# A change to a kernel

A Trainium2 kernel in Tile. Each change is traced through the code before it is run; then its result is given, and at the end why.

## The inputs

From the reference program:

~~~python
kernel_name = 'mk_seq_postln_d1_jaxref_r4_8a79c0'
~~~

The reference program's inputs, by name, type and shape:

~~~text
L0_attn_hidden_states: float32 [8, 1024, 256]
L0_attn_w_in: float32 [1024, 256]
L0_attn_w_conv: float32 [512, 1, 4]
L0_attn_w_xproj: float32 [96, 512]
L0_attn_w_dt: float32 [512, 64]
L0_attn_b_dt: float32 [512]
L0_attn_A_log: float32 [512, 16]
L0_attn_D: float32 [512]
L0_attn_w_out: float32 [256, 512]
L0_ffn_W_qkv: float32 [256, 768]
L0_ffn_b_qkv: float32 [768]
L0_ffn_W_gate: float32 [256, 8]
L0_ffn_b_gate: float32 [8]
L0_ffn_W_experts: float32 [8, 256, 256]
L0_ffn_b_experts: float32 [8, 256]
~~~

## The kernel

This version passes the check below.

~~~python
from contextlib import ExitStack
import concourse.bass as bass
import concourse.tile as tile
from concourse import mybir
from concourse._compat import with_exitstack
from concourse.masks import make_identity
F32 = mybir.dt.float32
F32R = mybir.dt.float32r
AF = mybir.ActivationFunctionType
ALU = mybir.AluOpType
AX = mybir.AxisListType
PSUM = bass.MemoryType.PSUM
DRAM = bass.MemoryType.DRAM
P = 128
H = 256
DIN = 512
NS = 16
R = 64
KC = 4
CH = DIN // P
HK = H // P
LT = 512
NH = 16
HD = 16
NE = 8
EPS = 1e-5
def step(gen):
    if gen is not None:
        next(gen, None)
def drain(gen):
    if gen is not None:
        for _ in gen:
            pass
SLOTS = """
ph1 e10 ph2 e11 ph3 e12 - e13
po0 po1 po2 po3 - pc0 pc1 e14
- e15 - yt0 yt1 pr0 pr1 pg
- q0 v0 q1 - pc2 pc3 v1
- px0 px1 e0 q2 pd0 pd1 -
- q3 gt e1 - pd2 pd3 e2
- e3 bi0 e4 bi1 pr2 pr3 e5
- e6 e7 - e8 - e9 ph0
""".split()
@with_exitstack
def scan_moe_layer(
    ctx, tc, outer, ident, x, x_t, w_in, w_conv, w_x, w_dt, b_dt, a_log, d_skip, w_out, sel,
    w_gate, b_gate, w_exp, b_exp, w_qkv, b_qk, acc, qk, v,
):
    nc = tc.nc
    NB, L, _ = x.shape
    NSTEP = L // LT
    TT = LT // P
    NM, NR, ND = 4, 4, 32
    ORDER = (0, 2, 1, 3)
    fw = outer.enter_context(tc.tile_pool(name="f_w", bufs=1))
    f1 = outer.enter_context(tc.tile_pool(name="f_1", bufs=1))
    f2 = outer.enter_context(tc.tile_pool(name="f_2", bufs=2))
    f4 = outer.enter_context(tc.tile_pool(name="f_4", bufs=4))
    e1 = ctx.enter_context(tc.tile_pool(name="s_e1", bufs=1))
    e2 = ctx.enter_context(tc.tile_pool(name="s_e2", bufs=2))
    wp = ctx.enter_context(tc.tile_pool(name="s_w", bufs=1))
    p1 = ctx.enter_context(tc.tile_pool(name="s_1", bufs=1))
    p2 = ctx.enter_context(tc.tile_pool(name="s_2", bufs=2))
    p5 = ctx.enter_context(tc.tile_pool(name="s_5", bufs=5))
    p6 = ctx.enter_context(tc.tile_pool(name="s_6", bufs=6))
    ps_a = ctx.enter_context(tc.tile_pool(name="s_psa", bufs=3, space=PSUM))
    ps_b = ctx.enter_context(tc.tile_pool(name="s_psb", bufs=1, space=PSUM))
    ps_m = ctx.enter_context(tc.tile_pool(name="s_psm", bufs=3, space=PSUM))
    ps_y = ctx.enter_context(tc.tile_pool(name="s_psy", bufs=1, space=PSUM))
    dp = ctx.enter_context(tc.tile_pool(name="s_dram", bufs=2, space=DRAM))
    steps = [(b, s) for b in range(NB) for s in range(NSTEP)]
    NSTEPS, QUADS = len(steps), CH * 4
    K = NSTEPS * QUADS
    work = [{} for _ in steps]
    quads = {}
    def load_x(i):
        b, s = steps[i]
        t = work[i]["xf"] = f2.tile([P, TT, H], F32, tag="xf", name=f"xf_{b}_{s}")
        nc.sync.dma_start(t, x[b, s * LT : (s + 1) * LT, :].rearrange("(t p) h -> p t h", p=P))
    def load_xt(i):
        b, s = steps[i]
        t = work[i]["xT"] = e1.tile([P, HK, LT], F32, tag="xT", name=f"xT_{b}_{s}")
        nc.sync.dma_start(t, x_t[b, :, s * LT : (s + 1) * LT].rearrange("(k p) t -> p k t", p=P))
    wi = e1.tile([P, HK, 2 * DIN], F32, name="wi")
    wir = w_in.rearrange("(k p) d -> p k d", p=P)
    load_xt(0)
    nc.sync.dma_start(wi[:, :, 0:DIN], wir[:, :, 0:DIN])
    wc = wp.tile([P, CH, NR], F32, name="wc")
    nc.sync.dma_start(wc, w_conv)
    sl = wp.tile([P, ND], F32, name="sl")
    nc.sync.dma_start(sl, sel)
    nc.sync.dma_start(wi[:, :, DIN:], wir[:, :, DIN:])
    wx = e1.tile([P, CH, R + 48], F32, name="wx")
    nc.vector.memset(wx, 0.0)
    wxr = w_x.rearrange("(c p) r -> p c r", p=P)
    nc.sync.dma_start(wx[:, :, 0 : R + NS], wxr[:, :, 0 : R + NS])
    nc.sync.dma_start(wx[:, :, R + 32 : R + 48], wxr[:, :, R + NS : R + 2 * NS])
    wd = e1.tile([R, DIN], F32, name="wd")
    nc.sync.dma_start(wd, w_dt)
    bd = wp.tile([P, CH], F32, name="bd")
    nc.sync.dma_start(bd, b_dt)
    dd = wp.tile([P, CH], F32, name="dd")
    nc.sync.dma_start(dd, d_skip)
    am = wp.tile([P, CH, 4, NR], F32, name="am")
    nc.sync.dma_start(am.rearrange("p c g r -> p (c g r)"), a_log)
    wo = fw.tile([P, CH, H], F32, name="wo")
    nc.sync.dma_start(wo, w_out.rearrange("(c p) h -> p c h", p=P))
    cw = e1.tile([P, CH, NR, ND], F32, name="cw")
    for c in range(CH):
        for r in range(NR):
            nc.vector.tensor_scalar_mul(cw[:, c, r, :], sl, wc[:, c, r : r + 1])
    amf = am.rearrange("p c g r -> p (c g r)")
    nc.scalar.activation(amf, amf, AF.Exp)
    nc.vector.tensor_scalar_mul(amf, amf, -1.0)
    dg = wp.tile([P, CH, P], F32, name="dg")
    for c in range(CH):
        nc.vector.tensor_scalar_mul(dg[:, c, :], ident, dd[:, c : c + 1])
    half = fw.tile([P, TT], F32, name="half")
    nc.gpsimd.memset(half, -0.5)
    zero = wp.tile([P, KC - 1], F32, name="zero")
    nc.gpsimd.memset(zero, 0.0)
    wg = fw.tile([P, HK, NE], F32, name="wg")
    nc.sync.dma_start(wg, w_gate.rearrange("(k p) e -> p k e", p=P))
    bg = fw.tile([1, NE], F32, name="bg")
    nc.sync.dma_start(bg, b_gate.unsqueeze(0))
    one = fw.tile([1, P], F32, name="one")
    nc.gpsimd.memset(one, 1.0)
    be = fw.tile([NE, H], F32, name="be")
    nc.sync.dma_start(be, b_exp)
    wr = fw.tile([P, HK, 3 * H], F32, name="wr")
    nc.sync.dma_start(wr, w_qkv.rearrange("(k p) f -> p k f", p=P))
    bqk = fw.tile([P, 2, HK], F32, name="bqk")
    nc.sync.dma_start(bqk, b_qk)
    lower = fw.tile([P, NE, NE], F32, name="lower")
    nc.gpsimd.memset(lower, 1.0)
    nc.gpsimd.affine_select(
        out=lower, in_=lower, compare_op=ALU.is_gt, fill=0.0, base=0,
        pattern=[[1, NE], [-1, NE]], channel_multiplier=0,
    )
    state = wp.tile([P, CH, 4, NR], F32, name="state")
    banks = [ps_m]
    def bank(name):
        return banks[0].tile([P, LT], F32, tag="mm", name=name)
    def project(name, i, col):
        pr = bank(name)
        for k in range(HK):
            nc.tensor.matmul(pr, wi[:, k, col : col + P], work[i]["xT"][:, k, :], start=(k == 0), stop=(k == HK - 1))
        return pr
    def load_taps(i, c):
        b, s = steps[i]
        t = work[i]["hx", c] = e2.tile([P, NR, LT], F32, tag="hx", name=f"hx_{i}_{c}")
        src = work[i]["hd", c].rearrange("(r d) t -> d r t", d=ND)
        for k in range(KC):
            nc.sync.dma_start(t[k::KC], src[:, :, s * LT + k : s * LT + k + LT])
    def unit_ph(i, c):
        b, s = steps[i]
        o = work[i]
        ph = project(f"ph_{i}_{c}", i, c * P)
        hd = work[i - 1]["hd", c] if s else dp.tile([P, KC - 1 + L], F32, tag=f"hd{c}", name=f"hd_{b}_{c}")
        o["hd", c] = hd
        hs = f4.tile([P, LT], F32, tag="st", name=f"hs_{i}_{c}")
        def read():
            nc.scalar.copy(hs, ph)
        def write():
            if s == 0:
                nc.sync.dma_start(hd[:, 0 : KC - 1], zero)
            nc.sync.dma_start(hd[:, KC - 1 + s * LT : KC - 1 + (s + 1) * LT], hs)
        yield 2, read
        yield 4, write
        if c < 2:
            yield 7, lambda: load_taps(i, c)
    def unit_pc(i, c):
        o = work[i]
        pc = o["pc", c] = bank(f"pc_{i}_{c}")
        hx = o.pop(("hx", c))
        for r in range(NR):
            nc.tensor.matmul(pc[ND * r : ND * r + ND, :], cw[:, c, r, :], hx[:, r, :], start=True, stop=True)
        if c < 2:
            yield 2, lambda: load_taps(i, c + 2)
        def read():
            for d in (c - 1, c):
                o["u", d] = p6.tile([P, LT], F32, tag="u", name=f"u_{i}_{d}")
                nc.scalar.activation(o["u", d], o.pop(("pc", d)), AF.Silu)
        if c % 2:
            yield 2, read
    def unit_px(i, j):
        o = work[i]
        if j == 0:
            o["px"] = bank(f"px_{i}")
        px = o["px"]
        for c in (2 * j, 2 * j + 1):
            nc.tensor.matmul(px[: R + 48, :], wx[:, c, :], o["u", c], start=(c == 0), stop=(c == CH - 1))
        def read():
            xd = o["xd"] = p2.tile([R + 48, LT], F32, tag="xd", name=f"xd_{i}")
            nc.scalar.copy(xd, px[: R + 48, :])
        def write():
            bc = o["bc"] = dp.tile([2, NS, LT], F32, tag="bc", name=f"bc_{i}")
            for a in range(2):
                nc.sync.dma_start(bc[a], o["xd"][R + 32 * a : R + 32 * a + NS, :])
        if j:
            yield 2, read
            yield 4, write
    def unit_pd(i, c):
        o = work[i]
        pd = o["pd", c] = bank(f"pd_{i}_{c}")
        nc.tensor.matmul(pd, wd[:, c * P : (c + 1) * P], o["xd"][0:R, :], start=True, stop=True)
        def read():
            for d in (c - 1, c):
                du = o["du", d] = p2.tile([P, 2, LT], F32, tag="du", name=f"du_{i}_{d}")
                nc.scalar.activation(du[:, 0, :], o.pop(("pd", d)), AF.Softplus, bias=bd[:, d : d + 1])
                nc.gpsimd.tensor_mul(du[:, 1, :], du[:, 0, :], o["u", d])
        def write(d):
            dl = o["dl", d] = dp.tile([P, 2, LT], F32, tag=f"dl{d}", name=f"dl_{i}_{d}")
            nc.sync.dma_start(dl, o.pop(("du", d)))
        if c % 2:
            yield 2, read
            yield 6, lambda: write(c - 1)
            yield 7, lambda: write(c)
    def unit_pr(i, c):
        o = work[i]
        o["pr", c] = project(f"pr_{i}_{c}", i, DIN + c * P)
        if c == 0:
            o["g"] = f2.tile([P, CH, LT], F32, tag="g", name=f"g_{i}")
        def read():
            for d in (c - 1, c):
                nc.scalar.activation(o["g"][:, d, :], o.pop(("pr", d)), AF.Silu)
        if c % 2:
            yield 2, read
    def unit_po(i, t):
        o = work[i]
        xt = o["xf"]
        if t == 0:
            for key, shape in (("mv", [P, TT, 2]), ("rs", [P, TT]), ("nm", [P, TT])):
                o[key] = f1.tile(shape, F32, tag=f"ln_{key}", name=f"{key}_s{i}")
        mv, rs, nm = o["mv"], o["rs"], o["nm"]
        po = bank(f"po_{i}_{t}")
        for c in range(CH):
            nc.tensor.matmul(
                po[:, 0:H], o["g"][:, c, t * P : (t + 1) * P], wo[:, c, :], start=(c == 0), stop=(c == CH - 1)
            )
        def read():
            nc.vector.tensor_add(xt[:, t, :], po[:, 0:H], xt[:, t, :])
            st = f2.tile([P, 6], F32, tag="ln_st", name=f"st_s{i}_{t}")
            nc.vector.bn_stats(st, xt[:, t, :])
            nc.vector.bn_aggr(mv[:, t, :], st)
        def scale():
            nc.gpsimd.tensor_scalar_add(rs, mv[:, :, 1], EPS)
            nc.gpsimd.tensor_tensor(rs, rs, half, ALU.pow)
            nc.gpsimd.tensor_mul(nm, mv[:, :, 0], rs)
            nc.gpsimd.tensor_scalar_mul(nm, nm, -1.0)
        def apply():
            for j in (t - 1, t):
                nc.scalar.activation(xt[:, j, :], xt[:, j, :], AF.Identity, bias=nm[:, j : j + 1], scale=rs[:, j : j + 1])
        yield 2, read
        if t == TT - 1:
            yield 2, scale
        if t % 2:
            yield 9 if t == 1 else 7, apply
    def unit_yt(i, k):
        b, s = steps[i]
        o = work[i]
        pt = bank(f"yt_{i}_{k}")
        for t in range(TT):
            nc.tensor.transpose(pt[:, t * P : (t + 1) * P], o["xf"][:, t, k * P : (k + 1) * P], ident)
        if k == 0:
            o["yT"] = f1.tile([P, HK, LT], F32, tag="yT", name=f"yT_{i}")
        def read():
            nc.scalar.copy(o["yT"][:, k, :], pt)
        yield 2, read
    def unit_q(i, n):
        b, s = steps[i]
        o = work[i]
        c, a = divmod(n, 2)
        pq = bank(f"pq_{i}_{n}")
        hi = f4.tile([P, LT], F32R, tag="st", name=f"hi_{i}_{n}")
        lo = f4.tile([P, LT], F32R, tag="st", name=f"lo_{i}_{n}")
        bias = bqk[:, a, c : c + 1]
        for k in range(HK):
            nc.tensor.matmul(
                pq, wr[:, k, a * H + c * P : a * H + (c + 1) * P], o["yT"][:, k, :], start=(k == 0), stop=(k == HK - 1)
            )
        def read():
            nc.scalar.activation(hi, pq, AF.Identity, bias=bias)
        def rest():
            nc.vector.scalar_tensor_tensor(lo, pq, bias, hi.bitcast(F32), ALU.add, ALU.subtract)
        def write():
            for j, t in ((0, hi), (1, lo)):
                nc.sync.dma_start(qk[b][c][a, :, j, s * LT : (s + 1) * LT], t.bitcast(F32))
        yield 2, read
        yield 3, rest
        yield 5, write
    def unit_v(i, t2):
        b, s = steps[i]
        o = work[i]
        pv = bank(f"pv_{i}_{t2}")
        for j in range(2):
            r = 2 * t2 + j
            for k in range(HK):
                nc.tensor.matmul(
                    pv[:, j * H : (j + 1) * H], o["yT"][:, k, r * P : (r + 1) * P], wr[:, k, 2 * H :],
                    start=(k == 0), stop=(k == HK - 1),
                )
        t = f4.tile([P, LT], F32, tag="st", name=f"v_{i}_{t2}")
        def write():
            rows = slice(s * LT + 2 * t2 * P, s * LT + 2 * (t2 + 1) * P)
            nc.sync.dma_start(
                v[b][rows, :].rearrange("(t p) h -> p t h", p=P), t.rearrange("p (t h) -> p t h", t=2)
            )
        yield 2, lambda: nc.scalar.copy(t, pv)
        yield 4, write
    def unit_pg(i, _):
        o = work[i]
        pg = bank(f"pg_{i}")[:, 0 : TT * NE].rearrange("p (t e) -> p t e", e=NE)
        for t in range(TT):
            for k in range(HK):
                nc.tensor.matmul(
                    pg[:, t, :], o["yT"][:, k, t * P : (t + 1) * P], wg[:, k, :], start=(k == 0), stop=False
                )
            nc.tensor.matmul(pg[:, t, :], one, bg, start=False, stop=True)
        full = [P, TT, NE, NE]
        lg = f1.tile([P, TT, NE], F32, tag="lg", name=f"lg_{i}")
        mx = f1.tile([P, TT], F32, tag="gmx", name=f"gmx_{i}")
        ex = f1.tile([P, TT, NE], F32, tag="gex", name=f"gex_{i}")
        sm = f1.tile([P, TT, 1], F32, tag="gsm", name=f"gsm_{i}")
        pairs = f1.tile([P, 2] + full[1:], F32, tag="gp", name=f"gp_{i}")
        gt, eq = pairs[:, 0], pairs[:, 1]
        rk = f1.tile([P, TT, NE], F32, tag="grk", name=f"grk_{i}")
        cb = o["cb"] = f1.tile([P, TT, NE], F32, tag="gcb", name=f"gcb_{i}")
        def logits():
            nc.vector.tensor_reduce(mx, pg, AX.X, ALU.max, negate=True)
            nc.scalar.copy(lg, pg)
        def compare():
            for t in range(TT):
                nc.scalar.activation(ex[:, t, :], pg[:, t, :], AF.Exp, bias=mx[:, t : t + 1], accum_out=sm[:, t, :])
            other = lg.unsqueeze(2).to_broadcast(full)
            own = pg.unsqueeze(3).to_broadcast(full)
            nc.vector.tensor_tensor(gt, other, own, ALU.is_gt)
            nc.vector.tensor_tensor(eq, other, own, ALU.is_equal)
        def ties():
            nc.vector.reciprocal(sm, sm)
            nc.gpsimd.tensor_mul(eq, eq, lower.unsqueeze(1).to_broadcast(full))
            nc.gpsimd.tensor_add(gt, gt, eq)
        def rank():
            nc.vector.tensor_reduce(rk, gt, AX.X, ALU.add)
        def chosen():
            nc.gpsimd.tensor_scalar(rk, rk, 1.5, None, ALU.is_lt)
            nc.gpsimd.tensor_mul(ex, ex, sm.to_broadcast([P, TT, NE]))
            nc.gpsimd.tensor_mul(cb, rk, ex)
        yield 2, logits
        yield 3, compare
        yield 4, ties
        yield 8, rank
        yield 9, chosen
    def unit_gt(i, _):
        o = work[i]
        pc = bank(f"pgt_{i}")
        for t in range(TT):
            nc.tensor.matmul(pc[:NE, t * P : (t + 1) * P], o["cb"][:, t, :], ident, start=True, stop=True)
        def read():
            o["cT"] = f1.tile([NE, LT], F32, tag="gp", name=f"gcT_{i}")
            nc.scalar.copy(o["cT"], pc[:NE, :])
        yield 2, read
    def unit_bi(i, t2):
        o = work[i]
        pe = bank(f"pbi_{i}_{t2}").rearrange("p (e f) -> p e f", e=2)
        for j in range(2):
            t = 2 * t2 + j
            nc.tensor.matmul(pe[:, j, :], o["cT"][:, t * P : (t + 1) * P], be, start=True, stop=True)
        xt = o["xf"][:, 2 * t2 : 2 * t2 + 2, :]
        yield 2, lambda: nc.vector.tensor_add(xt, pe, xt)
    weights = {}
    def load_experts(two):
        t = weights[two] = f2.tile([P, HK, 2, H], F32, tag="we", name=f"we_{two}")
        nc.sync.dma_start(t.rearrange("p k e f -> p (k e f)"), w_exp[two])
    def unit_e(i, n):
        b, s = steps[i]
        o = work[i]
        two, t = divmod(n, TT)
        xt = o["xf"]
        if t == 0:
            yield 1, lambda: load_experts((two + 1) % (NE // 2))
        pe = bank(f"pe_{i}_{n}")
        for k in range(HK):
            nc.tensor.matmul(
                pe, o["yT"][:, k, t * P : (t + 1) * P], weights[two][:, k].rearrange("p e f -> p (e f)"),
                start=(k == 0), stop=(k == HK - 1),
            )
        def read():
            for j in range(2):
                e = 2 * two + j
                nc.vector.scalar_tensor_tensor(
                    xt[:, t, :], pe[:, j * H : (j + 1) * H], o["cb"][:, t, e : e + 1], xt[:, t, :], ALU.mult, ALU.add
                )
        def write():
            nc.sync.dma_start(acc[b][s * LT : (s + 1) * LT, :].rearrange("(t p) h -> p t h", p=P), xt)
        yield 2, read
        if n == 2 * NE - 1:
            yield 4, write
    ahead = {"ph": unit_ph, "pc": unit_pc, "px": unit_px, "pd": unit_pd, "pr": unit_pr}
    behind = {
        "po": unit_po, "yt": unit_yt, "pg": unit_pg, "gt": unit_gt, "bi": unit_bi, "e": unit_e,
        "q": unit_q, "v": unit_v,
    }
    due = {}
    LOADS = ((42, 0, 0), (50, 0, 2), (50, 0, 1), (58, 0, 3), (56, 1, 0), (60, 1, 1), (0, 1, 2), (4, 1, 3))
    def readers(t):
        for read in due.pop(t, ()):
            read()
    def slot(t, last=False):
        i, j = divmod(t, len(SLOTS))
        if j == 56 and 0 < i + 2 < NSTEPS:
            load_xt(i + 2)
        if j == 40 and 0 <= i < NSTEPS:
            load_x(i)
        for at, a, g in LOADS:
            m = i + 1 if j > 8 else i
            if j == at and 0 < m < NSTEPS and i >= 0:
                load_bc(m, a, ORDER[g])
        if not last:
            readers(t)
        name = SLOTS[j].rstrip("0123456789")
        n = int(SLOTS[j][len(name) :] or 0)
        reads = ()
        if name in ahead:
            m = i + 2 if j >= 56 else i + 1
            if 0 <= m < NSTEPS:
                reads = ahead[name](m, n)
        elif name in behind:
            m = i - 2 if name == "e" and j < 24 else i - 1
            if 0 <= m < NSTEPS:
                reads = behind[name](m, n)
        for later, read in reads:
            due.setdefault(t + (later if not last else 0 if later < 4 else later - 2), []).append(read)
    def place(k):
        i, cj = divmod(k, QUADS)
        c, j = divmod(cj, 4)
        return i, c, ORDER[j], work[i]
    def copy_b(k):
        i, c, g, o = place(k)
        pb = quads["b", k] = ps_b.tile([P, LT], F32, tag="pb", name=f"pb_{k}")
        nc.scalar.copy(pb, o["bt", g])
    def load_bc(i, a, g):
        o = work[i]
        tag = ("bt", "ct")[a]
        t = o[tag, g] = p1.tile([P, LT], F32, tag=f"{tag}{g}", name=f"{tag}_{i}_{g}")
        rows = o["bc"][a, g :: 4, :].unsqueeze(0).to_broadcast([ND, NM, LT])
        nc.sync.dma_start(t, rows)
    def load_chunk(i, c):
        t = work[i]["ex", c] = p2.tile([P, NR, 2, LT], F32, tag="ex", name=f"ex_{i}_{c}")
        src = work[i].pop(("dl", c)).rearrange("(r d) a t -> d r (a t)", d=ND)
        for m in range(NM):
            nc.sync.dma_start(t[m::NM].rearrange("d r a t -> d r (a t)"), src)
    def exp(n):
        k, r = divmod(n, NR)
        if k >= K:
            return
        i, c, g, o = place(k)
        da = quads[k, r] = ps_a.tile([P, LT], F32, tag="da", name=f"da_{n}")
        nc.scalar.activation(da, o["ex", c][:, r, 0, :], AF.Exp, scale=am[:, c, g, r : r + 1])
    def times_b(k):
        if k >= K:
            return
        i, c, g, o = place(k)
        t = quads[k] = p5.tile([P, NR, LT], F32, tag="dz", name=f"dz_{k}")
        full = [P, NR, LT]
        if g < 2:
            nc.vector.tensor_mul(t, o["ex", c][:, :, 1, :], quads.pop(("b", k)).unsqueeze(1).to_broadcast(full))
        else:
            nc.gpsimd.tensor_mul(t, o["ex", c][:, :, 1, :], o["bt", g].unsqueeze(1).to_broadcast(full))
    def times_c(k):
        i, c, g, o = place(k)
        t = quads[k]
        nc.gpsimd.tensor_mul(t, t, o["ct", g].unsqueeze(1).to_broadcast([P, NR, LT]))
    def sum_states(k):
        i, c, g, o = place(k)
        if g == ORDER[0]:
            y = o["y"] = ps_y.tile([P, LT], F32, tag="y", name=f"y_{i}_{c}")
            nc.tensor.matmul(y, dg[:, c, :], o.pop(("u", c)), start=True, stop=True)
        y, t = o["y"], quads.pop(k)
        for r in range(NR):
            nc.tensor.matmul(
                y[ND * r : ND * r + ND, :], sl, t[:, r, :], start=False, stop=True, skip_group_check=True
            )
    def gate(k):
        i, c, g, o = place(k)
        if g == ORDER[-1]:
            nc.vector.tensor_mul(o["g"][:, c, :], o["y"], o["g"][:, c, :])
    eng = mybir.EngineType
    with tc.manual_schedule(engines={eng.PE, eng.Activation, eng.DVE, eng.Pool}):
        for t in range(-len(SLOTS) - 8, 0):
            slot(t)
        load_chunk(0, 0)
        for g in ORDER:
            load_bc(0, 0, g)
        for g in ORDER:
            load_bc(0, 1, g)
        load_chunk(0, 1)
        load_experts(0)
        copy_b(0)
        times_b(0)
        times_b(1)
        copy_b(2)
        exp(0)
        exp(1)
        for k in range(K + 2):
            i, cj = divmod(k, QUADS)
            for r in range(NR):
                if k < K:
                    _, c, g, _ = place(k)
                    da, t = quads.pop((k, r)), quads[k]
                    nc.vector.tensor_tensor_scan(
                        t[:, r, :], da, t[:, r, :],
                        0.0 if steps[i][1] == 0 else state[:, c, g, r : r + 1], ALU.mult, ALU.add,
                    )
                    exp(NR * k + r + 2)
                if r == 1:
                    times_b(k + 2)
                    if 0 <= k - 2 < K:
                        sum_states(k - 2)
                if r == 3:
                    if 0 <= k - 2 < K:
                        gate(k - 2)
                    if cj % 4 == 3 and k // 4 + 2 < CH * NSTEPS:
                        load_chunk(*divmod(k // 4 + 2, CH))
                    if k % 2 and k + 3 < K:
                        copy_b(k + 3)
                    if k < K:
                        if steps[i][1] + 1 < NSTEP:
                            nc.gpsimd.tensor_copy(state[:, c, g, :], quads[k][:, :, LT - 1])
                        times_c(k)
                slot(NR * k + r)
        for t in range(NR * (K + 2), NR * (K + 2) + 6):
            readers(t)
    def tail(pool):
        banks[0] = pool
        for t in range(NR * (K + 2), len(SLOTS) * (NSTEPS + 1) + 22):
            slot(t, last=True)
            yield
            readers(t)
            yield
    return tail
@with_exitstack
def attention_layer(ctx, tc, ident, acc_in, qk, v, b_v, signs, tail, out):
    nc = tc.nc
    NB = len(acc_in)
    S = acc_in[0].shape[0]
    NT = S // P
    QB = 512
    NQ = S // QB
    TQ = QB // P
    NP = NH // 2
    KS = 4 * HD
    RING = 4
    LEAD = 32
    TILES = 2 * NT
    PIECES = 18
    VW = HD + 1
    PARTS = 2
    KP = NT // 2
    HALVES = 2 * KP
    fp = ctx.enter_context(tc.tile_pool(name="a_f", bufs=1))
    wp = ctx.enter_context(tc.tile_pool(name="a_w", bufs=1))
    p1 = ctx.enter_context(tc.tile_pool(name="a_1", bufs=1))
    p2 = ctx.enter_context(tc.tile_pool(name="a_2", bufs=2))
    p6 = ctx.enter_context(tc.tile_pool(name="a_6", bufs=6))
    ps_s = ctx.enter_context(tc.tile_pool(name="a_pss", bufs=1, space=PSUM))
    ps_a = ctx.enter_context(tc.tile_pool(name="a_psa", bufs=1, space=PSUM))
    ps_m = ctx.enter_context(tc.tile_pool(name="a_psm", bufs=1, space=PSUM))
    bv = wp.tile([P, H], F32, name="bv")
    nc.sync.dma_start(bv, b_v.partition_broadcast(P))
    half = wp.tile([P, NT], F32, name="ahalf")
    nc.gpsimd.memset(half, -0.5)
    vaug = []
    for i in range(2):
        t = wp.tile([P, NT, NH * VW + 32 - VW], F32, name=f"vaug{i}")
        nc.gpsimd.memset(t, 1.0)
        vaug.append(t)
    qs, ks, ms = [], [], []
    for i in range(RING):
        qs.append(fp.tile([P, S], F32R, name=f"qs{i}"))
        ks.append(fp.tile([P, S], F32R, name=f"ks{i}"))
        t = wp.tile([P, S], F32R, name=f"ms{i}")
        nc.gpsimd.memset(t.bitcast(F32), 0.0)
        ms.append(t)
    ones = wp.tile([P, P], F32R, name="ones")
    nc.gpsimd.memset(ones.bitcast(F32), 1.0)
    sg = wp.tile([P, 2], F32, name="sg")
    nc.sync.dma_start(sg, signs)
    def load_batch(b, o):
        acc = o["acc"] = p2.tile([P, NT, H], F32, tag="acc", name=f"acc_{b}")
        nc.sync.dma_start(acc, acc_in[b].rearrange("(t p) h -> p t h", p=P))
        vs = p1.tile([P, NT, H], F32, tag="vs", name=f"vs_{b}")
        nc.sync.dma_start(vs, v[b].rearrange("(t p) h -> p t h", p=P))
        va = o["v"] = vaug[b % 2]
        for t in range(NT):
            nc.gpsimd.tensor_add(
                va[:, t, 0 : NH * VW].rearrange("p (h d) -> p h d", d=VW)[:, :, 0:HD],
                vs[:, t, :].rearrange("p (h d) -> p h d", d=HD), bv.rearrange("p (h d) -> p h d", d=HD),
            )
    pairs = [(b, p) for b in range(NB) for p in range(NP)]
    work = [{} for _ in range(NB)]
    def rows(i, a):
        b, p = pairs[i]
        c, r = divmod(2 * p, P // HD)
        return qk[b][c][a, HD * r : HD * (r + 2)]
    def load_pair(i):
        if i < len(pairs):
            nc.sync.dma_start(
                qs[i % RING].bitcast(F32), rows(i, 0).rearrange("d i s -> (d i) s").unsqueeze(1).to_broadcast([KS, 2, S])
            )
            for j in range(2):
                nc.sync.dma_start(
                    ks[i % RING].bitcast(F32)[j::2], rows(i, 1)[:, j, :].unsqueeze(1).to_broadcast([2 * HD, 2, S])
                )
    live = {}
    def load_keys(i):
        if i < len(pairs):
            kk = live["kk", i] = p1.tile([P, 2, S], F32, tag="kk", name=f"kk_{i}")
            nc.sync.dma_start(kk, rows(i, 1).unsqueeze(1).to_broadcast([2 * HD, 4, 2, S]))
    def differences(i):
        if i < len(pairs):
            kk = live.pop(("kk", i))
            kd = live["kd", i] = p2.tile([P, KP, P], F32R, tag="kd", name=f"kd_{i}")
            nc.gpsimd.tensor_add(kk[:, 0, :], kk[:, 0, :], kk[:, 1, :])
            k4 = kk[:, 0, :].rearrange("p (k o t) -> p k o t", k=KP, o=2)
            d = kk[:, 1, 0 : KP * P].rearrange("p (k t) -> p k t", k=KP)
            nc.gpsimd.tensor_sub(d, k4[:, :, 1, :], k4[:, :, 0, :])
            nc.gpsimd.tensor_scalar_mul(kd, d, sg[:, 0:1])
            nc.gpsimd.tensor_scalar_mul(d, d, sg[:, 1:2])
            nc.gpsimd.tensor_add(kd, d, kd.bitcast(F32))
    place = [0]
    def scores(name):
        return ps_s.tile([P, 2, QB], F32, tag=f"s{place[0]}", name=name)
    def maxima():
        def insert(i, mn):
            pt = ps_m.tile([P, P], F32, tag="mm", name=f"pm_{i}")
            nc.tensor.transpose(pt[:TILES, :], mn, ident)
            mr = p2.tile([TILES, PARTS, P], F32R, tag="mr", name=f"mr_{i}")
            nc.scalar.copy(mr[:, 0, :], pt[:TILES, :])
            nc.vector.tensor_sub(mr[:, 1, :], pt[:TILES, :], mr[:, 0, :].bitcast(F32))
            for l in range(PARTS):
                for hh in range(2):
                    nc.sync.dma_start(
                        ms[i % RING][KS * hh + l : KS * hh + l + 1, :].bitcast(F32),
                        mr[hh * NT : (hh + 1) * NT, l, :].bitcast(F32),
                    )
        mn = None
        for i, (b, p) in enumerate(pairs):
            qt_, kt_ = qs[i % RING], ks[i % RING]
            mh = p2.tile([P, 2, NT, NQ], F32, tag="mh", name=f"mh_{b}_{p}")
            for t in range(NT):
                for kh in range(NQ):
                    s = scores(f"sm_{b}_{p}_{t}_{kh}")
                    for hh in range(2):
                        rows = slice(KS * hh, KS * hh + KS)
                        nc.tensor.matmul(
                            s[:, hh, :], qt_[rows, t * P : (t + 1) * P], kt_[rows, kh * QB : (kh + 1) * QB],
                            start=True, stop=True,
                        )
                    nc.vector.tensor_reduce(mh[:, :, t, kh], s, AX.X, ALU.max)
                    if i and t == 1 and kh == 0:
                        insert(i - 1, mn)
                    yield
            mn = p2.tile([P, TILES], F32, tag="mn", name=f"mn_{b}_{p}")
            nc.vector.tensor_reduce(mn.rearrange("p (h t) -> p h t", h=2), mh, AX.X, ALU.max, negate=True)
        yield
        insert(i, mn)
        yield
    def score(h, o):
        i, m = divmod(h, HALVES)
        kp, q = divmod(m, NQ)
        cols = slice(q * QB, (q + 1) * QB)
        halves = [slice(KS * hh, KS * hh + KS) for hh in range(2)]
        if o == 0:
            s = live["s"] = scores(f"sc_{i}_{kp}_{q}")
            for hh, half in enumerate(halves):
                nc.tensor.matmul(s[:, hh, :], ones[half, :], ms[i % RING][half, cols], start=True, stop=False)
            for hh, half in enumerate(halves):
                nc.tensor.matmul(
                    s[:, hh, :], ks[i % RING][half, 2 * kp * P : (2 * kp + 1) * P], qs[i % RING][half, cols],
                    start=False, stop=True,
                )
        else:
            s = live.pop("s")
            for hh, half in enumerate(halves):
                nc.tensor.matmul(
                    s[:, hh, :], live["kd", i][half, kp, :], qs[i % RING][half, cols],
                    start=False, stop=True, skip_group_check=True,
                )
        e = live["es", i, 2 * kp + o, q] = p6.tile([P, 2, QB], F32, tag="es", name=f"es_{i}_{kp}_{q}_{o}")
        nc.scalar.activation(e, s, AF.Exp, scale=HD**-0.5)
        if o and m == HALVES - 1:
            live.pop(("kd", i))
            load_pair(i + RING)
    def weigh(n):
        i, kt = divmod(n, NT)
        b, p = pairs[i]
        va = work[b]["v"]
        if kt == 0:
            live["av"] = ps_a.tile([P, QB], F32, tag="av", name=f"av_{i}")
        av = live["av"]
        for q in range(NQ):
            es = live.pop(("es", i, kt, q))
            for hh in range(2):
                j, h = 2 * q + hh, 2 * p + hh
                nc.tensor.matmul(
                    av[32 * j : 32 * j + 32, :], va[:, kt, VW * h : VW * h + 32],
                    es[:, hh, :], start=(kt == 0), stop=(kt == NT - 1),
                )
        if kt == NT - 1:
            avs = live["avs"] = p2.tile([P, QB], F32, tag="avs", name=f"avs_{i}")
            nc.scalar.copy(avs, av)
    def collect(i):
        b, p = pairs[i]
        avs, acc = live.pop("avs"), work[b]["acc"]
        pt = ps_m.tile([P, TQ, NQ, 2, 32], F32, tag="mm", name=f"pa_{i}")
        for t in range(TQ):
            nc.tensor.transpose(
                pt[:, t].rearrange("p q h s -> p (q h s)"), avs[:, t * P : (t + 1) * P], ident
            )
        rc = p2.tile([P, TQ, NQ, 2, 1], F32, tag="rc", name=f"rc_{i}")
        nc.vector.reciprocal(rc, pt[:, :, :, :, HD : HD + 1])
        ot = p2.tile([P, NQ, TQ, 2, HD], F32, tag="ot", name=f"ot_{i}")
        for q in range(NQ):
            nc.vector.tensor_mul(
                ot[:, q], pt[:, :, q, :, 0:HD], rc[:, :, q].to_broadcast([P, TQ, 2, HD])
            )
        dst = acc[:, :, 2 * HD * p : 2 * HD * (p + 1)]
        nc.gpsimd.tensor_add(dst, dst, ot.rearrange("p q t h d -> p (q t) (h d)"))
    def normalize(b):
        acc = work[b]["acc"]
        mv = p2.tile([P, NT, 2], F32, tag="ln_mv", name=f"mv_a{b}")
        yield
        for t in range(NT):
            st = p2.tile([P, 6], F32, tag="ln_st", name=f"st_a{b}_{t}")
            nc.vector.bn_stats(st, acc[:, t, :])
            nc.vector.bn_aggr(mv[:, t, :], st)
            yield
        rs = p2.tile([P, NT], F32, tag="ln_rs", name=f"rs_a{b}")
        nc.gpsimd.tensor_scalar_add(rs, mv[:, :, 1], EPS)
        nc.gpsimd.tensor_tensor(rs, rs, half, ALU.pow)
        yield
        dst = out[b].rearrange("(t p) h -> p t h", p=P)
        for t2 in range(NT // 2):
            for t in (2 * t2, 2 * t2 + 1):
                eng = nc.gpsimd if b + 1 < NB else nc.vector
                eng.tensor_scalar(
                    acc[:, t, :], acc[:, t, :], mv[:, t, 0:1], rs[:, t : t + 1], ALU.subtract, ALU.mult
                )
            nc.sync.dma_start(dst[:, 2 * t2 : 2 * t2 + 2, :], acc[:, 2 * t2 : 2 * t2 + 2, :])
            yield
    for i in range(RING):
        load_pair(i)
    load_keys(0)
    ALL = HALVES * len(pairs)
    PER = HALVES * NP
    eng = mybir.EngineType
    with tc.manual_schedule(engines={eng.PE, eng.Activation, eng.DVE, eng.Pool}):
        mx = maxima()
        rest = tail(ps_m)
        for n in range(LEAD):
            if n != TILES + 2:
                step(rest)
            place[0] = n % 3
            step(mx)
            if n != TILES + 2:
                step(rest)
            if n == 2:
                load_batch(0, work[0])
            if n == 8:
                differences(0)
                load_keys(1)
        gens, due = [], 0.0
        for h in range(ALL + 4):
            i, m = divmod(h, HALVES)
            b = h // PER
            if h % PER == PER // 2 and b + 1 < NB:
                load_batch(b + 1, work[b + 1])
            place[0] = h % 2
            if h < ALL:
                score(h, 0)
            place[0] = 1 - h % 2
            step(mx)
            done = i - 1 if m == 2 else -1
            if 0 <= done < len(pairs):
                collect(done)
                if done % NP == NP - 1:
                    gens.insert(0, normalize(done // NP))
            if 0 <= h - 2 < ALL:
                weigh(h - 2)
            if h < ALL:
                score(h, 1)
            step(rest)
            place[0] = 2
            step(mx)
            step(rest)
            if m == HALVES // 2:
                differences(i + 1)
                load_keys(i + 2)
            for _ in range(2):
                due = min(due + PIECES / (2 * PER - LEAD - 12), 1.0)
                if gens and due >= 1.0:
                    due = min(due - 1.0, 0.5)
                    if next(gens[0], gens) is gens:
                        gens.pop(0)
        while gens:
            drain(gens.pop(0))
@with_exitstack
def tile_kernel(
    ctx: ExitStack, tc, x, x_t, w_in, w_conv, w_x, w_dt, b_dt, a_log, d_skip, w_out, sel,
    w_qkv, b_qk, b_v, signs, w_gate, b_gate, w_exp, b_exp, out,
):
    nc = tc.nc
    cpool = ctx.enter_context(tc.tile_pool(name="const", bufs=1))
    dpool = ctx.enter_context(tc.tile_pool(name="x2", bufs=1, space=DRAM))
    ident = cpool.tile([P, P], F32, name="ident")
    make_identity(nc, ident)
    NB, L, _ = x.shape
    acc = [dpool.tile([L, H], F32, tag=f"acc_{b}", name=f"acc_d{b}") for b in range(NB)]
    qk = [
        [dpool.tile([2, P, 2, L], F32, tag=f"qk_{b}_{c}", name=f"qk_{b}_{c}") for c in range(HK)] for b in range(NB)
    ]
    v = [dpool.tile([L, H], F32, tag=f"v_{b}", name=f"v_d{b}") for b in range(NB)]
    tail = scan_moe_layer(
        tc, ctx, ident, x, x_t, w_in, w_conv, w_x, w_dt, b_dt, a_log, d_skip, w_out, sel,
        w_gate, b_gate, w_exp, b_exp, w_qkv, b_qk, acc, qk, v,
    )
    attention_layer(tc, ident, acc, qk, v, b_v, signs, tail, out)
def kernel(**inputs):
    import numpy as np
    import concourse.bacc as bacc
    from concourse.bass_utils import run_bass_kernel_spmd
    i = {k.removeprefix("L0_attn_").removeprefix("L0_ffn_"): np.asarray(v) for k, v in inputs.items()}
    b_qkv = i["b_qkv"]
    laid = {
        "x": i["hidden_states"],
        "x_t": i["hidden_states"].transpose(0, 2, 1),
        "w_in": i["w_in"].T,
        "w_conv": i["w_conv"].reshape(CH, 4, 32, KC).transpose(2, 3, 0, 1).reshape(P, CH, 4),
        "w_x": i["w_xproj"].T,
        "w_dt": i["w_dt"].T,
        "b_dt": i["b_dt"].reshape(CH, P).T,
        "a_log": i["A_log"].reshape(CH, 4, 32, 4, 4).transpose(2, 3, 0, 4, 1).reshape(P, CH * 16),
        "d_skip": i["D"].reshape(CH, P).T,
        "w_out": i["w_out"].T,
        "sel": np.repeat(np.eye(32, dtype=np.float32), 4, axis=0),
        "w_qkv": i["W_qkv"],
        "b_qk": b_qkv[: 2 * H].reshape(2, H // P, P).transpose(2, 0, 1),
        "b_v": b_qkv[2 * H :],
        "signs": np.tile(np.array([[1.0, 0.0], [-1.0, 1.0]], np.float32), (P // 2, 1)),
        "w_gate": i["W_gate"],
        "b_gate": i["b_gate"],
        "w_exp": i["W_experts"].reshape(NE // 2, 2, H // P, P, H).transpose(0, 3, 2, 1, 4).reshape(NE // 2, P, 4 * H),
        "b_exp": i["b_experts"],
    }
    nc = bacc.Bacc("TRN2", target_bir_lowering=False, num_devices=1)
    arrays, args = {}, []
    for name, a in laid.items():
        a = np.ascontiguousarray(a)
        arrays[f"in_{name}"] = a
        args.append(nc.dram_tensor(f"in_{name}", a.shape, mybir.dt.from_np(a.dtype), kind="ExternalInput").ap())
    out = nc.dram_tensor("out_0", laid["x"].shape, F32, kind="ExternalOutput").ap()
    with tile.TileContext(nc) as tc:
        tile_kernel(tc, *args, out)
    r = run_bass_kernel_spmd(nc, [arrays], core_ids=[0])
    return r.results[0]["out_0"]
~~~

## The check

Each version is built for the chip and then run in the instruction-level simulator with its race detector on. The run must end, and the outputs must be finite and agree with the reference within bounds. A version can fail by a data race, a semaphore race, a deadlock, NaN or inf, wrong values, a read of memory that it has not written, or a refusal by the build. The simulator fills memory that was never written with NaN and refuses most reads of bytes that still belong to an earlier tile. Tile gives a tile its slot at its first write; tiles of one tag take their slots in the order in which the code first writes them, while other ready work may be reordered; a deadlock over slots is found when the kernel is built.

## Change 1, to the kernel above

~~~diff
--- before.py
+++ after.py
@@ -272,23 +272,13 @@
         o = work[i]
         c, a = divmod(n, 2)
         pq = bank(f"pq_{i}_{n}")
-        hi = f4.tile([P, LT], F32R, tag="st", name=f"hi_{i}_{n}")
-        lo = f4.tile([P, LT], F32R, tag="st", name=f"lo_{i}_{n}")
-        bias = bqk[:, a, c : c + 1]
+        t = f4.tile([P, LT], F32, tag="st", name=f"qk_{i}_{n}")
         for k in range(HK):
             nc.tensor.matmul(
                 pq, wr[:, k, a * H + c * P : a * H + (c + 1) * P], o["yT"][:, k, :], start=(k == 0), stop=(k == HK - 1)
             )
-        def read():
-            nc.scalar.activation(hi, pq, AF.Identity, bias=bias)
-        def rest():
-            nc.vector.scalar_tensor_tensor(lo, pq, bias, hi.bitcast(F32), ALU.add, ALU.subtract)
-        def write():
-            for j, t in ((0, hi), (1, lo)):
-                nc.sync.dma_start(qk[b][c][a, :, j, s * LT : (s + 1) * LT], t.bitcast(F32))
-        yield 2, read
-        yield 3, rest
-        yield 5, write
+        yield 2, lambda: nc.scalar.activation(t, pq, AF.Identity, bias=bqk[:, a, c : c + 1])
+        yield 4, lambda: nc.sync.dma_start(qk[b][c][a, :, s * LT : (s + 1) * LT], t)
     def unit_v(i, t2):
         b, s = steps[i]
         o = work[i]
@@ -562,6 +552,7 @@
     wp = ctx.enter_context(tc.tile_pool(name="a_w", bufs=1))
     p1 = ctx.enter_context(tc.tile_pool(name="a_1", bufs=1))
     p2 = ctx.enter_context(tc.tile_pool(name="a_2", bufs=2))
+    p4 = ctx.enter_context(tc.tile_pool(name="a_4", bufs=4))
     p6 = ctx.enter_context(tc.tile_pool(name="a_6", bufs=6))
     ps_s = ctx.enter_context(tc.tile_pool(name="a_pss", bufs=1, space=PSUM))
     ps_a = ctx.enter_context(tc.tile_pool(name="a_psa", bufs=1, space=PSUM))
@@ -577,14 +568,15 @@
         vaug.append(t)
     qs, ks, ms = [], [], []
     for i in range(RING):
-        qs.append(fp.tile([P, S], F32R, name=f"qs{i}"))
-        ks.append(fp.tile([P, S], F32R, name=f"ks{i}"))
+        pool = fp if i < 3 else wp
+        qs.append(pool.tile([P, S], F32R, name=f"qs{i}"))
+        ks.append(pool.tile([P, S], F32R, name=f"ks{i}"))
         t = wp.tile([P, S], F32R, name=f"ms{i}")
         nc.gpsimd.memset(t.bitcast(F32), 0.0)
         ms.append(t)
     ones = wp.tile([P, P], F32R, name="ones")
     nc.gpsimd.memset(ones.bitcast(F32), 1.0)
-    sg = wp.tile([P, 2], F32, name="sg")
+    sg = wp.tile([P, 4], F32, name="sg")
     nc.sync.dma_start(sg, signs)
     def load_batch(b, o):
         acc = o["acc"] = p2.tile([P, NT, H], F32, tag="acc", name=f"acc_{b}")
@@ -599,35 +591,34 @@
             )
     pairs = [(b, p) for b in range(NB) for p in range(NP)]
     work = [{} for _ in range(NB)]
-    def rows(i, a):
-        b, p = pairs[i]
-        c, r = divmod(2 * p, P // HD)
-        return qk[b][c][a, HD * r : HD * (r + 2)]
+    live = {}
     def load_pair(i):
         if i < len(pairs):
-            nc.sync.dma_start(
-                qs[i % RING].bitcast(F32), rows(i, 0).rearrange("d i s -> (d i) s").unsqueeze(1).to_broadcast([KS, 2, S])
-            )
-            for j in range(2):
-                nc.sync.dma_start(
-                    ks[i % RING].bitcast(F32)[j::2], rows(i, 1)[:, j, :].unsqueeze(1).to_broadcast([2 * HD, 2, S])
-                )
-    live = {}
-    def load_keys(i):
-        if i < len(pairs):
-            kk = live["kk", i] = p1.tile([P, 2, S], F32, tag="kk", name=f"kk_{i}")
-            nc.sync.dma_start(kk, rows(i, 1).unsqueeze(1).to_broadcast([2 * HD, 4, 2, S]))
-    def differences(i):
-        if i < len(pairs):
-            kk = live.pop(("kk", i))
-            kd = live["kd", i] = p2.tile([P, KP, P], F32R, tag="kd", name=f"kd_{i}")
-            nc.gpsimd.tensor_add(kk[:, 0, :], kk[:, 0, :], kk[:, 1, :])
-            k4 = kk[:, 0, :].rearrange("p (k o t) -> p k o t", k=KP, o=2)
-            d = kk[:, 1, 0 : KP * P].rearrange("p (k t) -> p k t", k=KP)
-            nc.gpsimd.tensor_sub(d, k4[:, :, 1, :], k4[:, :, 0, :])
-            nc.gpsimd.tensor_scalar_mul(kd, d, sg[:, 0:1])
-            nc.gpsimd.tensor_scalar_mul(d, d, sg[:, 1:2])
-            nc.gpsimd.tensor_add(kd, d, kd.bitcast(F32))
+            b, p = pairs[i]
+            c, r = divmod(2 * p, P // HD)
+            for a in range(2):
+                t = live["x", i, a] = fp.tile([P, S], F32, tag=f"x{a}", name=f"x_{i}_{a}")
+                rows = qk[b][c][a, HD * r : HD * (r + 2)]
+                nc.sync.dma_start(t, rows.unsqueeze(1).to_broadcast([2 * HD, 4, S]))
+    def split(i, part, eng=None):
+        if i >= len(pairs):
+            return
+        if part < 2:
+            t, x, a = (qs, ks)[part][i % RING], live.pop(("x", i, part)), part
+            if part:
+                d = live["d", i] = p1.tile([P, KP, P], F32, tag="d", name=f"d_{i}")
+                k4 = x.rearrange("p (k o t) -> p k o t", k=KP, o=2)
+                nc.gpsimd.tensor_sub(d, k4[:, :, 1, :], k4[:, :, 0, :])
+        else:
+            t = live["kd", i] = p4.tile([P, KP * P], F32R, tag="kd", name=f"kd_{i}")
+            x, a = live.pop(("d", i)).rearrange("p k t -> p (k t)"), 1
+        nc.scalar.activation(t, x, AF.Identity, scale=sg[:, 2 * a : 2 * a + 1])
+        low = sg[:, 2 * a + 1 : 2 * a + 2]
+        if eng is not None:
+            nc.vector.scalar_tensor_tensor(t, x, low, t.bitcast(F32), ALU.mult, ALU.add)
+        else:
+            nc.gpsimd.tensor_scalar_mul(x, x, low)
+            nc.gpsimd.tensor_add(t, x, t.bitcast(F32))
     place = [0]
     def scores(name):
         return ps_s.tile([P, 2, QB], F32, tag=f"s{place[0]}", name=name)
@@ -684,14 +675,13 @@
             s = live.pop("s")
             for hh, half in enumerate(halves):
                 nc.tensor.matmul(
-                    s[:, hh, :], live["kd", i][half, kp, :], qs[i % RING][half, cols],
+                    s[:, hh, :], live["kd", i][half, kp * P : (kp + 1) * P], qs[i % RING][half, cols],
                     start=False, stop=True, skip_group_check=True,
                 )
         e = live["es", i, 2 * kp + o, q] = p6.tile([P, 2, QB], F32, tag="es", name=f"es_{i}_{kp}_{q}_{o}")
         nc.scalar.activation(e, s, AF.Exp, scale=HD**-0.5)
         if o and m == HALVES - 1:
             live.pop(("kd", i))
-            load_pair(i + RING)
     def weigh(n):
         i, kt = divmod(n, NT)
         b, p = pairs[i]
@@ -749,15 +739,16 @@
                 )
             nc.sync.dma_start(dst[:, 2 * t2 : 2 * t2 + 2, :], acc[:, 2 * t2 : 2 * t2 + 2, :])
             yield
-    for i in range(RING):
-        load_pair(i)
-    load_keys(0)
+    load_pair(0)
     ALL = HALVES * len(pairs)
     PER = HALVES * NP
     eng = mybir.EngineType
     with tc.manual_schedule(engines={eng.PE, eng.Activation, eng.DVE, eng.Pool}):
         mx = maxima()
         rest = tail(ps_m)
+        for a in range(2):
+            split(0, a, nc.vector)
+        load_pair(1)
         for n in range(LEAD):
             if n != TILES + 2:
                 step(rest)
@@ -767,9 +758,13 @@
                 step(rest)
             if n == 2:
                 load_batch(0, work[0])
-            if n == 8:
-                differences(0)
-                load_keys(1)
+            if n in (4, 18):
+                i = 1 + n // 18
+                for a in range(2):
+                    split(i, a)
+                load_pair(i + 1)
+            if n in (6, 22, 30):
+                split((6, 22, 30).index(n), 2)
         gens, due = [], 0.0
         for h in range(ALL + 4):
             i, m = divmod(h, HALVES)
@@ -794,9 +789,10 @@
             place[0] = 2
             step(mx)
             step(rest)
-            if m == HALVES // 2:
-                differences(i + 1)
-                load_keys(i + 2)
+            if m in (0, 2, 4):
+                split(i + 3, m // 2)
+            if m == 6:
+                load_pair(i + 4)
             for _ in range(2):
                 due = min(due + PIECES / (2 * PER - LEAD - 12), 1.0)
                 if gens and due >= 1.0:
@@ -818,7 +814,7 @@
     NB, L, _ = x.shape
     acc = [dpool.tile([L, H], F32, tag=f"acc_{b}", name=f"acc_d{b}") for b in range(NB)]
     qk = [
-        [dpool.tile([2, P, 2, L], F32, tag=f"qk_{b}_{c}", name=f"qk_{b}_{c}") for c in range(HK)] for b in range(NB)
+        [dpool.tile([2, P, L], F32, tag=f"qk_{b}_{c}", name=f"qk_{b}_{c}") for c in range(HK)] for b in range(NB)
     ]
     v = [dpool.tile([L, H], F32, tag=f"v_{b}", name=f"v_d{b}") for b in range(NB)]
     tail = scan_moe_layer(
@@ -847,7 +843,9 @@
         "w_qkv": i["W_qkv"],
         "b_qk": b_qkv[: 2 * H].reshape(2, H // P, P).transpose(2, 0, 1),
         "b_v": b_qkv[2 * H :],
-        "signs": np.tile(np.array([[1.0, 0.0], [-1.0, 1.0]], np.float32), (P // 2, 1)),
+        "signs": np.tile(
+            np.array([[1, 0, 1, 0], [1, 0, -1, 1], [-1, 1, 1, 0], [-1, 1, -1, 1]], np.float32), (P // 4, 1)
+        ),
         "w_gate": i["W_gate"],
         "b_gate": i["b_gate"],
         "w_exp": i["W_experts"].reshape(NE // 2, 2, H // P, P, H).transpose(0, 3, 2, 1, 4).reshape(NE // 2, P, 4 * H),
~~~

### Trace

Step 1. The diff in order.
- `unit_q`: `hi`/`lo` (two "st" slots) become one F32 `t`. The DVE `rest` goes, and the write goes to `qk[b][c][a, :, s*LT...]`.
- Pools: new `p4` (`a_4`, bufs=4). `qs`/`ks` 0..2 stay in `fp`, and index 3 moves to `wp`. `sg` becomes [P, 4].
- `load_pair`: raw rows go into `x0`/`x1` tiles of `fp` (bufs=1), each row repeated four times. `load_keys` and `differences` go.
- `split(i, part, eng)`: parts 0 and 1 fill `qs`/`ks`. Part 1 also makes `d` (pool `p1`, tag "d"). Part 2 makes `kd` (pool `p4`) from `d`.
- `score`: `kd` is sliced flat, and `load_pair(i + RING)` goes.
- Prologue: `load_pair(0)`, `split(0, 0..1, nc.vector)`, `load_pair(1)`, then splits at n = 4, 6, 18, 22, 30.
- Main loop: `split(i + 3, m // 2)` at m = 0, 2, 4, and `load_pair(i + 4)` at m = 6.
- The DRAM `qk` becomes [2, P, L], and the host `signs` has four columns.

Step 2. `unit_q`. The tile `t` is written at +2 by ScalarE from `pq` with a [P,1] bias. It is stored at +4. In `last` mode these become +0 and +2. PSUM is read by ScalarE only, which is legal. The DRAM shape [2, P, L] matches `[a, :, s*LT:(s+1)*LT]`, giving [128, 512]. Halving the "st" demand removes pressure and adds no wait.

Step 3. Row layout. Are the four product terms still formed? Partition 4d+r holds row d for r = 0..3. The columns of `sg` for q (0, 1) are r0 (1,0), r1 (1,0), r2 (-1,1), r3 (-1,1), giving hi, hi, lo, lo. For k (2, 3) they are (1,0), (-1,1), (1,0), (-1,1), giving hi, lo, hi, lo. The sums over r cover hi·hi, hi·lo, lo·hi and lo·lo. The first write rounds ±x to F32R, and the second adds x or 0. `np.tile(4x4, (32, 1))` is [128, 4] and matches `sg`. The values are right.

Step 4. Does the in-place multiply destroy x before `d` is taken? In part 1 `nc.gpsimd.tensor_sub(d, ...)` comes first, then the activation reads x, then `tensor_scalar_mul(x, x, low)`. The order of the trace carries those dependencies. `kd` is [P, 512] and the slice `kp * P : (kp + 1) * P` with kp up to 3 ends at 512. This closes.

Step 5. Space. The shapes need NQ = 2 (four 32-row blocks in `av`), so S = 1024 and NT = 8. Outer pools: const 512, `fw` 12160, `f1` 6752, `f2` 32816, `f4` 8192, in all 60432. Attention: `fp` 6·4096 + 2·4096 = 32768. `wp` is 1024 + 32 + 18368 + 8192 + 16384 + 512 + 16 = 44528. `p1` is 8192 + 2048 = 10240, `p2` about 25328, `p4` 4·2048 = 8192 and `p6` 24576. The total is 206064 bytes plus padding of some hundreds. The Trainium skill's SBUF page gives about 208 KiB usable, or 212992 bytes. It fits by several KiB.

Step 6. The `x` slots. `x_0_a` is last used in `split(0, a)`, and `load_pair(1)` follows. `x_1` is used at n = 4, then `load_pair(2)` follows. `x_2` is used at n = 18, then `load_pair(3)`. `x_3` is used at i = 0, m = 0 and 2, and `load_pair(4)` comes at m = 6. Each new write is traced after the last reader of the old tile, so one slot each is enough.

Step 7. The `qs`/`ks` ring. `split(i + 3)` at block i writes index (i+3)%4, which is pair i-1's. Its last score came at m = 7 of block i-1. The maxima stream leads by 32 pieces at 16 per pair, so at block i it works on pair i+2, split in the previous block or at n = 18. Pair 1 is needed from n = 16 and was split at n = 4. No slot or order problem is found here.

Step 8. The `d` slot. `live["d", i] = p1.tile([P, KP, P], F32, tag="d", ...)` has one slot. Could a second `d` be written before the first is done? The prologue by hand:
- Before the loop, `split(0, 1, nc.vector)`: Pool writes `d_0`, which takes the only slot.
- n = 4: `i = 1 + 4 // 18 = 1`, `split(1, 0)`, `split(1, 1)`. Pool's `tensor_sub(d_1, ...)` is the first write of `d_1`.
- n = 6: `split(0, 2)`. ScalarE reads `d_0` into `kd_0`, then Pool does `tensor_scalar_mul(x, x, low)` on `d_0` and `tensor_add(t, x, ...)`.
So `d_0` has accessors at n = 6, after the first write of `d_1` at n = 4.

Step 9. Can the n = 6 work go ahead? The whole loop stands inside `tc.manual_schedule(engines={eng.PE, eng.Activation, eng.DVE, eng.Pool})`, which names Pool and Activation, so their streams keep written order. Pool reaches `tensor_sub(d_1)` and needs the slot of `d_0`. The slot is released only after every accessor of `d_0`, among them the Pool multiply and add behind that same `tensor_sub`. ScalarE is caught as well. At n = 4 the activation of `split(1, 1)` reads only x, but the release still needs the Pool instructions. The cycle lies on one engine, and no timing breaks it.

Step 10. Does the pattern repeat? `d_1` would be read at n = 22 while `d_2` is first written at n = 18: the same cycle again. In the main loop, `split(3, 1)` at m = 2 and `split(3, 2)` at m = 4 alternate properly, so one slot suffices there. Only the prologue breaks.

Step 11. The `kd` slots. `kd_0`, `kd_1` and `kd_2` are made in the prologue and `kd_3` at block 0, m = 4. `kd_4` comes at block 1, m = 4, after `kd_0` finished at block 0, m = 7. Four slots serve.

Step 12. Weighing. Values, space, the ring and the `x` tiles hold. The single `d` slot of `p1` must hold `d_0` until n = 6 while `d_1` claims it at n = 4 in fixed Pool order. That is certain on every schedule that keeps Pool's order, and it is met while the kernel is being built, before any value exists. The forecast is a deadlock over slots.

Verdict before the run: it deadlocks (chance of passing: 4 in 100).

### Result

The version deadlocked.

~~~text
DeadlockException: Deadlock detected!
Tile x_2_1_12133 (needed by I-12134, InstDMACopy from kernel.py::602) is waiting for a slot of tag 'x1' of pool 'a_f' (bufs=1); all of that tag's slots are held by x_1_1_12045.
Tile acc_2_15223 (needed by I-15224, InstDMACopy from kernel.py::583) is waiting for a slot of tag 'acc' of pool 'a_2' (bufs=2); all of that tag's slots are held by acc_0_12090, acc_1_13353.
Tile vs_2_15225 (needed by I-15226, InstDMACopy from kernel.py::585) is waiting for a slot of tag 'vs' of pool 'a_1' (bufs=1); all of that tag's slots are held by vs_1_13355.
Tile d_1_12126 (needed by I-12127, InstTensorTensor from kernel.py::611) is waiting for a slot of tag 'd' of pool 'a_1' (bufs=1); all of that tag's slots are held by d_0_12039.
Tile x_3_0_12279 (needed by I-12280, InstDMACopy from kernel.py::602) is waiting for a slot of tag 'x0' of pool 'a_f' (bufs=1); all of that tag's slots are held by x_2_0_12131.
Tile we_2_12772 (needed by I-12773, InstDMACopy from kernel.py::364) is waiting for a slot of tag 'we' of pool 'f_2' (bufs=2); all of that tag's slots are held by we_0_11953, we_1_12357.
If the tiles on a line above must be live at the same time, raise bufs= for their tag or give some of them another tag.
  line 861, in kernel: with tile.TileContext(nc) as tc:
~~~

## Trying a fix

Steps 8 to 10 found it: `d_1`, needed by the `tensor_sub` at line 611, waits for tag 'd' (bufs=1), held by `d_0` until n = 6. Each part 2 must precede the next `d`, before n = 4 and n = 18; reordering costs no space.

~~~diff
--- before.py
+++ after.py
@@ -764,6 +764,6 @@
                     split(i, a)
                 load_pair(i + 1)
-            if n in (6, 22, 30):
-                split((6, 22, 30).index(n), 2)
+            if n in (2, 6, 22):
+                split((2, 6, 22).index(n), 2)
         gens, due = [], 0.0
         for h in range(ALL + 4):
~~~

`d_0` is now consumed at n = 2 before `d_1` at n = 4, `d_1` at n = 6 before `d_2` at n = 18, and `d_2` at n = 22 before `d_3` in block 0. Three early `kd` tiles fit the four slots, and no space is added. The other lines of the message should clear as followers. What remains is a fault hidden behind the deadlock, in space or values; the recount in the trace speaks against both. Chance of passing: 86 in 100.

The patched version passed the check.

The run confirms that the new order frees each `d` in time, and that no fault in space or values was hidden behind the deadlock; the patched version was not run on a chip. The patch cures the fault for the check and undoes no part of the change. Three `kd` tiles are made earlier and held longer, and part 2 shifts ahead in Pool and ScalarE order. Later blocks need no mending.

## Why change 1 failed

The message shows `d_1` waiting for the one slot of tag 'd', held by `d_0`. The code gives the reason: a tile's first write waits until every use of the tile that holds its slot is done, and here two of those uses, Pool's multiply and add on `d_0`, stand behind that write in the Pool order that `tc.manual_schedule` fixes. Before the change, `differences` made its difference and turned it into `kd` within one call, so no other pair's write could come between.

On a chip. The build stops while the instructions are being ordered, so no program exists and nothing reaches a chip.

The trace in hindsight. The forecast was right. Step 8 decided it, by setting the first write of `d_1` at n = 4 against the uses of `d_0` at n = 6; step 9 closed the way out through reordering. Its words that ScalarE is caught as well go too far for the cycle: the activation at n = 6 needs no new slot of `d`, and the cycle closes on Pool alone. The recount gives 206064 bytes again in step 5, and 16 pieces per pair again in step 7. Step 10 named a second cycle, `d_2` at n = 18 against `d_1` read at n = 22; the patched version does not have it, since it reads `d_1` at n = 6. The pass of the patched version settles, for the simulator, the doubts on the `x` slots, the four `kd` slots, the space and the split arithmetic.

To carry over. When a change splits a producer and its consumer into separate calls placed at hand-picked loop trips, list for each tag the trip of every first write and every last use, prologue included. With N slots, a tile's first write must not stand, in an engine's fixed order, ahead of uses of N earlier tiles of its tag, or ahead of work that such uses wait for.
